# A change to a kernel

A Trainium2 kernel in Tile for eight cores. Each change is traced through the code before it is run; then its result is given, and at the end why.

## The reference

~~~python
import numpy as np
import jax
import jax.numpy as jnp
def _softmax(x, axis=-1):
    return jax.nn.softmax(x, axis=axis)
def _gelu(x):
    return jax.nn.gelu(x, approximate=True)
def _silu(x):
    return jax.nn.silu(x)
def _sigmoid(x):
    return jax.nn.sigmoid(x)
def _layernorm(x, axis=-1, eps=1e-05):
    m = jnp.mean(x, axis=axis, keepdims=True)
    v = jnp.var(x, axis=axis, keepdims=True)
    return (x - m) / jnp.sqrt(v + eps)
def _scatter_add(tgt, idx, src, axis=0):
    return tgt.at[idx].add(src)
def _segment_sum(src, seg, n):
    return jax.ops.segment_sum(src, seg, n)
kernel_name = 'mk_seq_postln_d1_jaxref_r8_642313'
def setup_float32(seed: int=0):
    np.random.seed(seed)
    _w = jnp.asarray
    def _L0_attn_setup():
        import jax, jax.numpy as jnp
        import numpy as np
        D_MODEL = 128
        NUM_HEADS = 16
        HEAD_DIM = D_MODEL // NUM_HEADS
        ALPHA = 1.0
        key = jax.random.key(0)
        ks = jax.random.split(key, 9)
        B, T, D = (2, 256, D_MODEL)
        s = 1.0 / np.sqrt(D)
        inp = {'x': jax.random.normal(ks[0], (B, T, D), dtype=jnp.float32), 'Wq': jax.random.uniform(ks[1], (D, D), jnp.float32, -s, s), 'bq': jax.random.uniform(ks[2], (D,), jnp.float32, -s, s), 'Wk': jax.random.uniform(ks[3], (D, D), jnp.float32, -s, s), 'bk': jax.random.uniform(ks[4], (D,), jnp.float32, -s, s), 'Wv': jax.random.uniform(ks[5], (D, D), jnp.float32, -s, s), 'bv': jax.random.uniform(ks[6], (D,), jnp.float32, -s, s), 'Wo': jax.random.uniform(ks[7], (D, D), jnp.float32, -s, s), 'bo': jax.random.uniform(ks[8], (D,), jnp.float32, -s, s)}
        return inp
    _L0_attn_in = _L0_attn_setup()
    def _L0_ffn_setup():
        import jax, jax.numpy as jnp
        import numpy as np
        D_IN, D_HID = (128, 512)
        def _ternary(key, shape):
            return jax.random.randint(key, shape, -1, 2).astype(jnp.float32)
        def _tlin(x, w, s):
            return jnp.einsum('bsi,oi->bso', x, w) * s
        key = jax.random.key(0)
        ks = jax.random.split(key, 12)
        inv = lambda fan: 1.0 / np.sqrt(fan).astype(np.float32)
        return {'x': jax.random.normal(ks[0], (4, 256, D_IN), dtype=jnp.float32), 'w1_w': _ternary(ks[1], (D_HID, D_IN)), 'w1_s': jax.random.uniform(ks[2], (D_HID,), dtype=jnp.float32) * inv(D_IN), 'w2_w': _ternary(ks[3], (D_HID, D_IN)), 'w2_s': jax.random.uniform(ks[4], (D_HID,), dtype=jnp.float32) * inv(D_IN), 'h1_w': _ternary(ks[5], (D_HID, D_HID)), 'h1_s': jax.random.uniform(ks[6], (D_HID,), dtype=jnp.float32) * inv(D_HID), 'h2_w': _ternary(ks[7], (D_HID, D_HID)), 'h2_s': jax.random.uniform(ks[8], (D_HID,), dtype=jnp.float32) * inv(D_HID), 'w3_w': _ternary(ks[9], (D_IN, D_HID)), 'w3_s': jax.random.uniform(ks[10], (D_IN,), dtype=jnp.float32) * inv(D_HID)}
    _L0_ffn_in = _L0_ffn_setup()
    _d = {'L0_attn_x': _L0_attn_in['x'], 'L0_attn_Wq': _L0_attn_in['Wq'], 'L0_attn_bq': _L0_attn_in['bq'], 'L0_attn_Wk': _L0_attn_in['Wk'], 'L0_attn_bk': _L0_attn_in['bk'], 'L0_attn_Wv': _L0_attn_in['Wv'], 'L0_attn_bv': _L0_attn_in['bv'], 'L0_attn_Wo': _L0_attn_in['Wo'], 'L0_attn_bo': _L0_attn_in['bo'], 'L0_ffn_w1_w': _L0_ffn_in['w1_w'], 'L0_ffn_w1_s': _L0_ffn_in['w1_s'], 'L0_ffn_w2_w': _L0_ffn_in['w2_w'], 'L0_ffn_w2_s': _L0_ffn_in['w2_s'], 'L0_ffn_h1_w': _L0_ffn_in['h1_w'], 'L0_ffn_h1_s': _L0_ffn_in['h1_s'], 'L0_ffn_h2_w': _L0_ffn_in['h2_w'], 'L0_ffn_h2_s': _L0_ffn_in['h2_s'], 'L0_ffn_w3_w': _L0_ffn_in['w3_w'], 'L0_ffn_w3_s': _L0_ffn_in['w3_s']}
    _x0 = _d['L0_attn_x']
    _d['L0_attn_x'] = jax.random.normal(jax.random.fold_in(jax.random.key(0), 1), (32, 256, 128), dtype=_x0.dtype)
    del _x0
    return _d
def reference_float32(L0_attn_x, L0_attn_Wq, L0_attn_bq, L0_attn_Wk, L0_attn_bk, L0_attn_Wv, L0_attn_bv, L0_attn_Wo, L0_attn_bo, L0_ffn_w1_w, L0_ffn_w1_s, L0_ffn_w2_w, L0_ffn_w2_s, L0_ffn_h1_w, L0_ffn_h1_s, L0_ffn_h2_w, L0_ffn_h2_s, L0_ffn_w3_w, L0_ffn_w3_s):
    def _L0_attn_ref(x, Wq, bq, Wk, bk, Wv, bv, Wo, bo):
        import jax, jax.numpy as jnp
        import numpy as np
        D_MODEL = 128
        NUM_HEADS = 16
        HEAD_DIM = D_MODEL // NUM_HEADS
        ALPHA = 1.0
        B, T, D = x.shape
        H, hd = (NUM_HEADS, HEAD_DIM)
        def split_heads(y):
            return y.reshape(B, T, H, hd).transpose(0, 2, 1, 3)
        Q = split_heads(x @ Wq.T + bq)
        K = split_heads(x @ Wk.T + bk)
        V = split_heads(x @ Wv.T + bv)
        scores = jnp.einsum('bhid,bhjd->bhij', Q, K) / jnp.sqrt(jnp.float32(hd))
        t = jnp.arange(T)
        delta = t[:, None] - t[None, :]
        causal_mask = delta < 0
        decay = jnp.where(causal_mask, 0.0, -delta.astype(jnp.float32) ** ALPHA)
        scores = jnp.where(causal_mask, -jnp.inf, scores) + decay
        attn = jax.nn.softmax(scores, axis=-1)
        out = jnp.einsum('bhij,bhjd->bhid', attn, V)
        out = out.transpose(0, 2, 1, 3).reshape(B, T, D)
        return out @ Wo.T + bo
    def _L0_ffn_ref(x, w1_w, w1_s, w2_w, w2_s, h1_w, h1_s, h2_w, h2_s, w3_w, w3_s):
        import jax, jax.numpy as jnp
        import numpy as np
        D_IN, D_HID = (128, 512)
        def _ternary(key, shape):
            return jax.random.randint(key, shape, -1, 2).astype(jnp.float32)
        def _tlin(x, w, s):
            return jnp.einsum('bsi,oi->bso', x, w) * s
        h = jax.nn.silu(_tlin(x, w1_w, w1_s)) * _tlin(x, w2_w, w2_s)
        h = jax.nn.gelu(_tlin(h, h1_w, h1_s), approximate=False)
        h = jax.nn.gelu(_tlin(h, h2_w, h2_s), approximate=False)
        return _tlin(h, w3_w, w3_s)
    x = L0_attn_x
    x = _layernorm(x + _L0_attn_ref(x, L0_attn_Wq, L0_attn_bq, L0_attn_Wk, L0_attn_bk, L0_attn_Wv, L0_attn_bv, L0_attn_Wo, L0_attn_bo), axis=-1)
    x = _layernorm(x + _L0_ffn_ref(x, L0_ffn_w1_w, L0_ffn_w1_s, L0_ffn_w2_w, L0_ffn_w2_s, L0_ffn_h1_w, L0_ffn_h1_s, L0_ffn_h2_w, L0_ffn_h2_s, L0_ffn_w3_w, L0_ffn_w3_s), axis=-1)
    return x
_drawn_inputs = setup_float32
def setup_float32(seed=0):
    import zlib
    import numpy as np
    out = dict(_drawn_inputs(seed))
    spreads = {}
    factors = {'L0_attn_bq': 8.0,
     'L0_attn_bk': 8.0,
     'L0_ffn_w1_w': 8.0,
     'L0_ffn_w1_s': 8.0,
     'L0_ffn_w2_w': 8.0,
     'L0_ffn_w2_s': 8.0,
     'L0_ffn_h1_w': 8.0,
     'L0_ffn_h1_s': 8.0,
     'L0_ffn_h2_w': 8.0,
     'L0_ffn_h2_s': 8.0,
     'L0_ffn_w3_w': 8.0,
     'L0_ffn_w3_s': 8.0}
    for name, (base, spread) in spreads.items():
        noise = np.random.default_rng([zlib.crc32(name.encode()), seed]).standard_normal(out[name].shape)
        drawn = base * np.exp(spread * noise) if base else spread * noise
        out[name] = jnp.asarray(drawn.astype(out[name].dtype))
    for name, factor in factors.items():
        out[name] = (out[name] * factor).astype(out[name].dtype)
    return out
def setup_inputs():
    return {k: jnp.asarray(v).astype(jnp.bfloat16) for k, v in setup_float32(0).items()}
def reference(**inputs):
    out = reference_float32(**{k: v.astype(jnp.float32) for k, v in inputs.items()})
    return jax.tree.map(lambda v: v.astype(jnp.bfloat16), out)
~~~

## The kernel

This version passes the check below. Lines that stand in the diff are not repeated here, as marked.

~~~python
# ... lines 1 to 3 stand in the diff
import concourse.tile as tile
from concourse import mybir
BF = mybir.dt.bfloat16
F32 = mybir.dt.float32
# ... lines 8 to 14 stand in the diff
    ident = np.eye(128, dtype=np.float32)
    cen = ident - 1.0 / 128.0
    place = np.zeros((128, 2, 128), np.float32)
    for g in range(2):
        for r in range(4):
            for c in range(16):
                place[64 * g + 16 * r + c, g, 32 * r + c] = 1.0
    pos = np.arange(256, dtype=np.float32)
    xq = np.zeros((128, 256), np.float32)
    xk = np.zeros((128, 256), np.float32)
    for r in range(4):
        xq[32 * r + 16] = 1.0
        xk[32 * r + 16] = pos
        xq[32 * r + 17] = -pos
        xk[32 * r + 17] = 1.0
    msk = np.zeros((128, 2), np.float32)
# ... lines 31 to 299 stand in the diff
~~~

## The check

Each version is built for the chip and then run in the instruction-level simulator with its race detector on. The run must end, and the outputs must be finite and agree with the reference within bounds. A version can fail by a data race, a semaphore race, a deadlock, NaN or inf, wrong values, a read of memory that it has not written, or a refusal by the build. The simulator fills memory that was never written with NaN and refuses most reads of bytes that still belong to an earlier tile. Tile gives a tile its slot at its first write; tiles of one tag take their slots in the order in which the code first writes them, while other ready work may be reordered; a deadlock over slots is found when the kernel is built.

## Change 1, to the kernel above

~~~diff
--- before.py
+++ after.py
@@ -1,3 +1,4 @@
+import contextlib
 import numpy as np
 import ml_dtypes
 import concourse.bass as bass
@@ -8,7 +9,9 @@
 ACTF = mybir.ActivationFunctionType
 ALU = mybir.AluOpType
 AX = mybir.AxisListType
+ENG = mybir.EngineType
 R8 = [list(range(8))]
+ISQ = float(1.0 / np.sqrt(8.0))
 def input_shard_spec():
     return {}
 def _consts():
@@ -31,269 +34,296 @@
     for r in range(4):
         msk[32 * r:32 * r + 8, 0] = 1.0
         msk[32 * r + 8:32 * r + 16, 1] = 1.0
-    out = np.concatenate([ident, cen, place.reshape(128, 256), xq, xk, msk], axis=1)
+    causal = np.where((np.arange(128) % 64)[:, None] <= np.arange(64)[None, :], 3e38, 0.0)
+    out = np.concatenate([ident, cen, place.reshape(128, 256), msk, xq, xk, causal], axis=1)
     return np.ascontiguousarray(out.astype(ml_dtypes.bfloat16))
 def kernel(tc, ins, outs):
     nc = tc.nc
     out = outs[0]
     cdram = nc.inline_tensor(_consts(), name="kconsts")
-    NC = 128 + 128 + 256 + 256 + 256 + 2
+    CA = 514
+    CB = 576
     pid = nc.sync.partition_id()
-    import contextlib
     with contextlib.ExitStack() as st:
         cp = st.enter_context(tc.sbuf_pool(name="const", bufs=1))
         wp = st.enter_context(tc.sbuf_pool(name="work", bufs=2))
-        ep = st.enter_context(tc.sbuf_pool(name="exp", bufs=4))
-        pb = st.enter_context(tc.psum_pool(name="pbig", bufs=3))
+        ep = st.enter_context(tc.sbuf_pool(name="exp", bufs=6))
+        pb = st.enter_context(tc.psum_pool(name="pbig", bufs=2))
+        pa = st.enter_context(tc.psum_pool(name="pacc", bufs=1))
         ps = st.enter_context(tc.psum_pool(name="psml", bufs=2))
         def big(name):
             return pb.tile([128, 2, 512], F32, name=name, tag="big")
         def sml(shape, dt, name):
             return ps.tile(shape, dt, name=name, tag="sml")
         x = ins["L0_attn_x"]
-        cst = cp.tile([128, NC], BF, name="cst")
-        nc.scalar.dma_start(out=cst[:], in_=cdram[:, :])
-        xs = cp.tile([128, 8, 128], BF, name="xs")
-        nc.sync.dma_start(
-            out=xs[:],
-            in_=x[bass.ds(pid * 4, 4), :, :].rearrange("b (t p) d -> p (b t) d", p=128))
+        xT = cp.tile([128, 1024], BF, name="xT")
+        for hf in range(2):
+            nc.sync.dma_start_transpose(
+                out=xT[:, 512 * hf:512 * hf + 512].rearrange("p (o c) -> p o c", o=1),
+                in_=x[bass.ds(pid * 4 + 2 * hf, 2), :, :].rearrange("b t d -> (b t) d"))
+        ca = cp.tile([128, CA], BF, name="ca")
+        cb = cp.tile([128, CB], BF, name="cb")
         wqkvo = cp.tile([128, 4, 128], BF, name="wqkvo")
-        bias = cp.tile([128, 4], BF, name="bias")
+        nc.scalar.dma_start(out=ca[:], in_=cdram[:, 0:CA])
         for i, n in enumerate(["q", "k", "v", "o"]):
             nc.scalar.dma_start(out=wqkvo[:, i], in_=ins["L0_attn_W" + n][:, :])
+        vec = cp.tile([32, 128], BF, name="vec")
+        nc.gpsimd.memset(vec[:], 0.0)
         for i, n in enumerate(["q", "k", "v", "o"]):
-            nc.gpsimd.dma_start(out=bias[:, i:i + 1], in_=ins["L0_attn_b" + n][:].rearrange("(p o) -> p o", o=1))
-        w12 = cp.tile([128, 2, 4, 128], BF, name="w12")
-        h12 = cp.tile([128, 2, 4, 512], BF, name="h12")
+            nc.gpsimd.dma_start(out=vec[i:i + 1], in_=ins["L0_attn_b" + n][:].rearrange("(o p) -> o p", o=1))
+        nc.gpsimd.dma_start(out=cb[:], in_=cdram[:, CA:CA + CB])
+        nc.gpsimd.dma_start(out=vec[4:5], in_=ins["L0_ffn_w3_s"][:].rearrange("(o p) -> o p", o=1))
+        for i, n in enumerate(["w1", "w2", "h1", "h2"]):
+            nc.gpsimd.dma_start(out=vec[5 + 4 * i:9 + 4 * i], in_=ins[f"L0_ffn_{n}_s"][:].rearrange("(b p) -> b p", p=128))
+        w12T = cp.tile([128, 2, 512], BF, name="w12T")
+        h12T = cp.tile([128, 2, 4, 512], BF, name="h12T")
         w3 = cp.tile([128, 512], BF, name="w3")
-        sc = cp.tile([128, 4, 4], BF, name="sc")
-        s3 = cp.tile([128, 1], BF, name="s3")
         for i in range(2):
-            nc.sync.dma_start(out=w12[:, i], in_=ins[f"L0_ffn_w{i+1}_w"][:, :].rearrange("(b p) i -> p b i", p=128))
+            nc.sync.dma_start_transpose(out=w12T[:, i:i + 1], in_=ins[f"L0_ffn_w{i+1}_w"][:, :])
         for i in range(2):
-            nc.sync.dma_start(out=h12[:, i], in_=ins[f"L0_ffn_h{i+1}_w"][:, :].rearrange("(b p) i -> p b i", p=128))
+            nc.sync.dma_start_transpose(out=h12T[:, i], in_=ins[f"L0_ffn_h{i+1}_w"][:, :])
         nc.sync.dma_start(out=w3[:], in_=ins["L0_ffn_w3_w"][:, :])
-        for i, n in enumerate(["w1", "w2", "h1", "h2"]):
-            nc.gpsimd.dma_start(out=sc[:, i], in_=ins[f"L0_ffn_{n}_s"][:].rearrange("(b p) -> p b", p=128))
-        nc.gpsimd.dma_start(out=s3[:], in_=ins["L0_ffn_w3_s"][:].rearrange("(p o) -> p o", o=1))
-        ident = cst[:, 0:128]
-        cen = cst[:, 128:256]
-        place = cst[:, 256:512].rearrange("p (g c) -> p g c", g=2)
-        xq = cst[:, 512:768]
-        xk = cst[:, 768:1024]
-        msk = cst[:, 1024:1026]
+        ident = ca[:, 0:128]
+        cen = ca[:, 128:256]
+        place = ca[:, 256:512].rearrange("p (g c) -> p g c", g=2)
+        msk = ca[:, 512:514]
+        xq = cb[:, 0:256]
+        xk = cb[:, 256:512]
+        causal = cb[:, 512:576]
+        warm = cp.tile([128, 1], F32, name="warm")
+        nc.vector.memset(warm[:], 0.0)
+        nc.scalar.activation(warm[:], warm[:], ACTF.Exp)
+        VZ = cp.tile([128, 8, 4, 160], BF, name="VZ")
+        nc.vector.memset(VZ[:, 0:4], 0.0)
+        nc.gpsimd.memset(VZ[:, 4:8], 0.0)
+        OZ = cp.tile([128, 160], BF, name="OZ")
+        nc.vector.memset(OZ[:], 0.0)
+        nc.vector.memset(OZ[:].rearrange("p (k c) -> p k c", c=40)[:, :, 0:8], 1.0)
+        mhalf = cp.tile([128, 8], F32, name="mhalf")
+        nc.gpsimd.memset(mhalf[:], -0.5)
+        ZZ = cp.tile([128, 2, 64], BF, name="ZZ")
+        nc.vector.memset(ZZ[:], 0.0)
         wqT = cp.tile([128, 2, 128], BF, name="wqT")
         wkT = cp.tile([128, 2, 128], BF, name="wkT")
         wvT = cp.tile([128, 128], BF, name="wvT")
+        woT = cp.tile([128, 128], BF, name="woT")
         woC = cp.tile([128, 128], BF, name="woC")
-        pw = big("pw")
-        nc.tensor.matmul(pw[:, 0, 0:256], lhsT=wqkvo[:, 0], rhs=place[:], start=True, stop=True)
-        nc.tensor.matmul(pw[:, 0, 256:512], lhsT=wqkvo[:, 1], rhs=place[:], start=True, stop=True)
-        nc.tensor.matmul(pw[:, 1, 0:128], lhsT=wqkvo[:, 2], rhs=ident, start=True, stop=True)
-        nc.tensor.matmul(pw[:, 1, 128:256], lhsT=wqkvo[:, 3], rhs=cen, start=True, stop=True)
-        for g in range(2):
-            nc.tensor.matmul(pw[:, 1, 256 + g:257 + g], lhsT=place[:, g], rhs=bias[:, 0:1], start=True, stop=True)
-            nc.tensor.matmul(pw[:, 1, 258 + g:259 + g], lhsT=place[:, g], rhs=bias[:, 1:2], start=True, stop=True)
-        nc.vector.tensor_copy(wqT[:].rearrange("p g c -> p (g c)"), pw[:, 0, 0:256])
-        nc.vector.tensor_copy(wkT[:].rearrange("p g c -> p (g c)"), pw[:, 0, 256:512])
-        nc.vector.tensor_copy(wvT[:], pw[:, 1, 0:128])
-        nc.vector.tensor_copy(woC[:], pw[:, 1, 128:256])
-        bqk = cp.tile([128, 4], F32, name="bqk")
-        nc.vector.tensor_copy(bqk[:], pw[:, 1, 256:260])
-        ISQ = float(1.0 / np.sqrt(8.0))
+        cols = cp.tile([128, 32], F32, name="cols")
+        colb = cp.tile([128, 4], BF, name="colb")
+        bo = cp.tile([128, 1], F32, name="bo")
+        xTb = cp.tile([128, 1024], BF, name="xTb")
+        cens3 = cp.tile([128, 128], BF, name="cens3")
+        w3C = cp.tile([128, 4, 128], BF, name="w3C")
         mskf = cp.tile([128, 2], F32, name="mskf")
-        nc.vector.tensor_copy(mskf[:], msk)
         bqs = cp.tile([128, 2], F32, name="bqs")
-        nc.vector.tensor_scalar(bqs[:], bqk[:, 0:2], ISQ, None, op0=ALU.mult)
         bks = cp.tile([128, 2, 2], F32, name="bks")
-        for g in range(2):
-            nc.vector.tensor_tensor(bks[:, g], mskf[:], bqk[:, 2 + g:3 + g].to_broadcast([128, 2]), op=ALU.mult)
         QB = cp.tile([128, 2, 256], F32, name="QB")
         KB = cp.tile([128, 2, 2, 256], F32, name="KB")
-        for g in range(2):
-            nc.vector.tensor_scalar(QB[:, g], xq, bqs[:, g:g + 1], None, op0=ALU.add)
-            for v in range(2):
-                nc.vector.tensor_scalar(KB[:, g, v], xk, bks[:, g, v:v + 1], None, op0=ALU.add)
-        xT = cp.tile([128, 8, 128], BF, name="xT")
-        xTb = cp.tile([128, 8, 128], BF, name="xTb")
-        for hh in range(2):
-            px = sml([128, 4, 128], BF, "px")
-            for t in range(4):
-                nc.tensor.transpose(px[:, t], xs[:, 4 * hh + t], ident)
-            nc.vector.tensor_copy(xT[:, 4 * hh:4 * hh + 4], px[:])
-            nc.gpsimd.tensor_scalar(xTb[:, 4 * hh:4 * hh + 4], xT[:, 4 * hh:4 * hh + 4], bias[:, 3:4], None, op0=ALU.add)
-        diag = cp.tile([128, 4, 4, 128], BF, name="diag")
-        for i in range(4):
-            for b in range(4):
-                nc.gpsimd.tensor_scalar(diag[:, i, b], ident, sc[:, i, b:b + 1], None, op0=ALU.mult)
-        cens3 = cp.tile([128, 128], BF, name="cens3")
-        nc.gpsimd.tensor_scalar(cens3[:], cen, s3[:], None, op0=ALU.mult)
-        w12T = cp.tile([128, 2, 4, 128], BF, name="w12T")
-        h12T = cp.tile([128, 2, 4, 4, 128], BF, name="h12T")
-        w3C = cp.tile([128, 4, 128], BF, name="w3C")
-        def prep_w12():
-            p = big("pwf")
-            for i in range(2):
-                for b in range(4):
-                    nc.tensor.matmul(p[:, i, b * 128:(b + 1) * 128], lhsT=w12[:, i, b], rhs=diag[:, i, b], start=True, stop=True)
-            nc.vector.tensor_copy(w12T[:].rearrange("p i b c -> p i (b c)"), p[:])
-        def prep_h(i, half):
-            p = big("pwf")
-            for kk in range(2):
-                k = 2 * half + kk
-                for b in range(4):
-                    nc.tensor.matmul(p[:, kk, b * 128:(b + 1) * 128], lhsT=h12[:, i, b, k * 128:(k + 1) * 128], rhs=diag[:, 2 + i, b], start=True, stop=True)
-            nc.vector.tensor_copy(h12T[:, i, 2 * half:2 * half + 2].rearrange("p k b c -> p k (b c)"), p[:])
-        def prep_w3():
-            p = big("pwf")
-            for k in range(4):
-                nc.tensor.matmul(p[:, 0, k * 128:(k + 1) * 128], lhsT=w3[:, k * 128:(k + 1) * 128], rhs=cens3[:], start=True, stop=True)
-            nc.vector.tensor_copy(w3C[:].rearrange("p k c -> p (k c)"), p[:, 0])
-        V = cp.tile([128, 8, 16, 9], BF, name="V")
-        nc.gpsimd.memset(V[:, :, :, 8:9], 1.0)
-        VM = cp.tile([128, 4, 16, 2, 9], BF, name="VM")
-        nc.gpsimd.memset(VM[:], 0.0)
-        nc.gpsimd.memset(VM[0:64, :, :, 0, 8:9], 1.0)
-        nc.gpsimd.memset(VM[64:128, :, :, 1, 8:9], 1.0)
-        mhalf = cp.tile([128, 8], F32, name="mhalf")
-        nc.gpsimd.memset(mhalf[:], -0.5)
         QT = cp.tile([128, 2, 4, 256], BF, name="QT")
         KT = cp.tile([128, 2, 2, 4, 256], BF, name="KT")
-        attn = cp.tile([128, 8, 128], BF, name="attn")
-        attnT = cp.tile([128, 8, 128], BF, name="attnT")
+        attnT = cp.tile([128, 1024], BF, name="attnT")
         xn = cp.tile([128, 8, 128], BF, name="xn")
-        xnT = cp.tile([128, 8, 128], BF, name="xnT")
-        y = cp.tile([128, 8, 128], BF, name="y")
-        every = cp.tile([128, 8, 8, 128], BF, name="every")
-        def qkv(hf):
-            xh = xT[:, 4 * hf:4 * hf + 4].rearrange("p t c -> p (t c)")
+        xnT = cp.tile([128, 1024], BF, name="xnT")
+        y = cp.tile([128, 2, 512], BF, name="y")
+        every = cp.tile([128, 2, 8, 512], BF, name="every")
+        def prep_attn():
+            p0 = sml([128, 512], F32, "p0")
+            nc.tensor.matmul(p0[:, 0:256], lhsT=wqkvo[:, 0], rhs=place[:], start=True, stop=True)
+            nc.tensor.matmul(p0[:, 256:512], lhsT=wqkvo[:, 1], rhs=place[:], start=True, stop=True)
+            nc.vector.tensor_copy(wqT[:].rearrange("p g c -> p (g c)"), p0[:, 0:256])
+            nc.vector.tensor_copy(wkT[:].rearrange("p g c -> p (g c)"), p0[:, 256:512])
+            p1 = sml([128, 512], F32, "p1")
+            nc.tensor.matmul(p1[:, 0:32], lhsT=vec[:], rhs=ident[0:32, 0:32], start=True, stop=True)
+            nc.vector.tensor_copy(cols[:], p1[:, 0:32])
+            nc.vector.tensor_copy(colb[:], p1[:, 0:4])
             for g in range(2):
-                p = big("pqk")
-                nc.tensor.matmul(p[:, 0], lhsT=wqT[:, g], rhs=xh, start=True, stop=True)
-                nc.tensor.matmul(p[:, 1], lhsT=wkT[:, g], rhs=xh, start=True, stop=True)
-                nc.vector.scalar_tensor_tensor(
-                    QT[:, g, 2 * hf:2 * hf + 2], p[:, 0].rearrange("p (b c) -> p b c", b=2), ISQ,
-                    QB[:, g:g + 1].to_broadcast([128, 2, 256]), op0=ALU.mult, op1=ALU.add)
+                nc.tensor.matmul(p1[:, 32 + g:33 + g], lhsT=place[:, g], rhs=colb[:, 0:1], start=True, stop=True)
+                nc.tensor.matmul(p1[:, 34 + g:35 + g], lhsT=place[:, g], rhs=colb[:, 1:2], start=True, stop=True)
+            nc.vector.tensor_copy(mskf[:], msk)
+            nc.vector.tensor_scalar(bqs[:], p1[:, 32:34], ISQ, None, op0=ALU.mult)
+            for g in range(2):
+                nc.vector.tensor_tensor(bks[:, g], mskf[:], p1[:, 34 + g:35 + g].to_broadcast([128, 2]), op=ALU.mult)
+            for g in range(2):
+                nc.vector.tensor_scalar(QB[:, g], xq, bqs[:, g:g + 1], None, op0=ALU.add)
                 for v in range(2):
-                    nc.vector.scalar_tensor_tensor(
-                        KT[:, g, v, 2 * hf:2 * hf + 2], p[:, 1].rearrange("p (b c) -> p b c", b=2), mskf[:, v:v + 1],
-                        KB[:, g, v:v + 1].to_broadcast([128, 2, 256]), op0=ALU.mult, op1=ALU.add)
+                    nc.vector.tensor_scalar(KB[:, g, v], xk, bks[:, g, v:v + 1], None, op0=ALU.add)
+        def prep_vo():
+            p2 = sml([128, 512], F32, "p2")
+            wop = cp.tile([128, 128], BF, name="wop")
+            nc.gpsimd.tensor_copy(wop[:].rearrange("p (c k d) -> p c k d", k=4, c=4), wqkvo[:, 3].rearrange("p (k c d) -> p c k d", k=4, c=4))
+            nc.tensor.matmul(p2[:, 0:128], lhsT=wqkvo[:, 2], rhs=ident, start=True, stop=True)
+            nc.scalar.activation(wvT[:], p2[:, 0:128], ACTF.Copy)
+            nc.tensor.matmul(p2[:, 128:256], lhsT=wqkvo[:, 3], rhs=ident, start=True, stop=True)
+            nc.tensor.matmul(p2[:, 256:384], lhsT=wop[:], rhs=cen, start=True, stop=True)
+            nc.scalar.activation(woT[:], p2[:, 128:256], ACTF.Copy)
+            nc.scalar.activation(woC[:], p2[:, 256:384], ACTF.Copy)
+        def prep_bo():
+            p3 = sml([128, 512], F32, "p3")
+            nc.tensor.matmul(p3[:, 0:1], lhsT=woT[:], rhs=colb[:, 2:3], start=True, stop=True)
+            nc.vector.tensor_tensor(bo[:], cols[:, 3:4], p3[:, 0:1], op=ALU.add)
+            nc.vector.tensor_scalar(xTb[:], xT[:], bo[:], None, op0=ALU.add)
+        def prep_w3():
+            nc.vector.tensor_scalar(cens3[:], cen, cols[:, 4:5], None, op0=ALU.mult)
+            p = sml([128, 512], F32, "pw3")
+            for k in range(4):
+                nc.tensor.matmul(p[:, k * 128:(k + 1) * 128], lhsT=w3[:, k * 128:(k + 1) * 128], rhs=cens3[:], start=True, stop=True)
+            nc.vector.tensor_copy(w3C[:].rearrange("p k c -> p (k c)"), p[:])
+        def proj_q(hf, g):
+            p = sml([128, 2, 256], F32, "pq")
+            nc.tensor.matmul(p[:], lhsT=wqT[:, g], rhs=xT[:, 512 * hf:512 * hf + 512], start=True, stop=True)
+            nc.vector.scalar_tensor_tensor(QT[:, g, 2 * hf:2 * hf + 2], p[:], ISQ, QB[:, g:g + 1].to_broadcast([128, 2, 256]), op0=ALU.mult, op1=ALU.add)
+        def proj_k(hf, g):
+            p = sml([128, 2, 256], F32, "pk")
+            nc.tensor.matmul(p[:], lhsT=wkT[:, g], rhs=xT[:, 512 * hf:512 * hf + 512], start=True, stop=True)
+            for v in range(2):
+                nc.vector.scalar_tensor_tensor(KT[:, g, v, 2 * hf:2 * hf + 2], p[:], mskf[:, v:v + 1], KB[:, g, v:v + 1].to_broadcast([128, 2, 256]), op0=ALU.mult, op1=ALU.add)
+        def proj_v(hf):
             p = sml([128, 4, 128], F32, "pv")
             for t in range(4):
+                c0 = 512 * hf + 128 * t
                 if t % 2 == 0:
-                    nc.tensor.matmul(p[:, t], lhsT=xT[:, 4 * hf + t], rhs=wvT[:], start=True, stop=True)
+                    nc.tensor.matmul(p[:, t], lhsT=xT[:, c0:c0 + 128], rhs=wvT[:], start=True, stop=True)
                 else:
-                    nc.tensor.matmul(p[0:64, t], lhsT=xT[:, 4 * hf + t, 64:128], rhs=wvT[:], start=True, stop=True)
-                    nc.tensor.matmul(p[64:128, t], lhsT=xT[:, 4 * hf + t, 0:64], rhs=wvT[:], start=True, stop=True)
-            nc.vector.tensor_copy(V[:, 4 * hf:4 * hf + 4, :, 0:8], p[:].rearrange("p t (h d) -> p t h d", h=16))
-            for bb in range(2):
-                b = 2 * hf + bb
-                nc.gpsimd.tensor_copy(VM[0:64, b, :, 0, 0:8], V[0:64, 2 * b, :, 0:8])
-                nc.gpsimd.tensor_copy(VM[64:128, b, :, 1, 0:8], V[64:128, 2 * b + 1, :, 0:8])
-        def attention(b):
-            Es = []
-            for g in range(2):
-                for r in range(4):
-                    s = big("s")
-                    e = ep.tile([128, 2, 320], BF, name="e", tag="e", bufs=10)
+                    nc.tensor.matmul(p[0:64, t], lhsT=xT[:, c0 + 64:c0 + 128], rhs=wvT[:], start=True, stop=True)
+                    nc.tensor.matmul(p[64:128, t], lhsT=xT[:, c0:c0 + 64], rhs=wvT[:], start=True, stop=True)
+            for t in range(4):
+                dst = VZ[:, 4 * hf + t].rearrange("p c (k e) -> p c k e", e=40)[:, :, :, 0:8]
+                src = p[:, t].rearrange("p (k c d) -> p c k d", k=4, c=4)
+                if hf == 0:
+                    nc.scalar.activation(dst, src, ACTF.Copy)
+                else:
+                    nc.vector.tensor_copy(dst, src)
+        Es = {}
+        acc = {}
+        def qk(n):
+            b, k, v = n // 8, (n // 2) % 4, n % 2
+            g, rp = k // 2, k % 2
+            s = big("s")
+            e = ep.tile([128, 2, 5, 64], BF, name="e", tag="e")
+            for (o0, j, c0, i0, w) in ((0, 0, 0, 0, 128), (64, 1, 128, 64, 192), (0, 3, 128, 192, 64), (64, 2, 0, 128, 128), (0, 0, 192, 128, 128)):
+                for bb in range(2):
+                    r = 2 * rp + bb
                     rr = slice(32 * r, 32 * r + 32)
-                    for v in range(2):
-                        k, q = KT[rr, g, v, b], QT[rr, g, b]
-                        for (o0, j, c0, i0, n) in ((0, 3, 0, 192, 64), (0, 0, 64, 0, 256), (64, 2, 0, 192, 64), (64, 2, 64, 128, 64), (64, 1, 128, 64, 192)):
-                            nc.tensor.matmul(s[o0:o0 + 64, v, c0:c0 + n], lhsT=k[:, 64 * j:64 * j + 64], rhs=q[:, i0:i0 + n], start=True, stop=True, tile_position=(32 * r, o0))
-                    nc.scalar.activation(e[:], s[:, :, 0:320], ACTF.Exp)
-                    for o0 in (0, 64):
-                        es = e[o0:o0 + 64, :, o0:o0 + 128].rearrange("p h (k c) -> p h k c", k=2)
-                        nc.gpsimd.affine_select(es, es, pattern=[[0, 2], [0, 2], [1, 64]], compare_op=ALU.is_ge, fill=0.0, base=0, channel_multiplier=-1)
-                    Es.append(e)
-            po = sml([128, 2, 16, 9], F32, "po")
-            for h in range(16):
-                e = Es[h // 2][:, h % 2]
-                v01, v32 = V[:, 2 * b, h], V[:, 2 * b + 1, h]
-                nc.tensor.matmul(po[0:64, :, h], lhsT=e[:, 64:128], rhs=VM[:, b, h], start=True, stop=False, skip_group_check=True)
-                nc.tensor.matmul(po[64:128, 0, h], lhsT=e[:, 128:192], rhs=v01, start=True, stop=True, skip_group_check=True)
-                nc.tensor.matmul(po[64:128, 1, h], lhsT=e[:, 0:64], rhs=v32, start=False, stop=False, skip_group_check=True)
-                nc.tensor.matmul(po[:, 1, h], lhsT=e[:, 192:320], rhs=v01, start=False, stop=True, skip_group_check=True)
-            rc = wp.tile([128, 32, 1], F32, name="rc")
-            pov = po[:].rearrange("p t h d -> p (t h) d")
-            nc.vector.reciprocal(rc[:], pov[:, :, 8:9])
-            nc.vector.tensor_tensor(attn[:, 2 * b:2 * b + 2].rearrange("p t (h d) -> p (t h) d", h=16), pov[:, :, 0:8], rc[:].to_broadcast([128, 32, 8]), op=ALU.mult)
-        S128 = float(np.sqrt(128.0))
+                    nc.tensor.matmul(s[o0:o0 + 64, bb, c0:c0 + w], lhsT=KT[rr, g, v, b, 64 * j:64 * j + 64], rhs=QT[rr, g, b, i0:i0 + w], start=True, stop=True, tile_position=(32 * r, o0))
+            nc.scalar.activation(e[:].rearrange("p h k c -> p h (k c)"), s[:, :, 0:320], ACTF.Exp)
+            em = e[:, :, 0:3:2, :]
+            mb = causal.rearrange("p (a c) -> p a c", a=1).rearrange("p (x a) c -> p x a c", x=1).to_broadcast([128, 2, 2, 64])
+            nc.vector.tensor_tensor(em, em, mb, op=ALU.min)
+            Es[n] = e
+        def av(q):
+            b, k = q // 4, q % 4
+            if k == 0:
+                acc[b] = (pa.tile([128, 2, 256], F32, name="accT", tag="accT"), pa.tile([128, 2, 256], F32, name="accB", tag="accB"))
+            aT, aB = acc[b]
+            if k == 0:
+                for c in range(4):
+                    nc.tensor.matmul(aB[32 * c:32 * c + 32, :, 0:64], lhsT=ZZ[64:128, 0, 0:32], rhs=ZZ[64:128], start=True, stop=True, tile_position=(64, 32 * c), skip_group_check=True)
+            for u in range(2):
+                for (o0, t, c0, i0, w) in ((0, 0, 0, 0, 128), (64, 0, 128, 64, 192), (0, 0, 192, 128, 128), (64, 1, 0, 128, 128), (0, 1, 128, 192, 64)):
+                    dst = aT if o0 == 0 else aB
+                    for c in range(4):
+                        bb, v = c // 2, c % 2
+                        e = Es[2 * q + v][o0:o0 + 64, bb].rearrange("p k c -> p (k c)")
+                        l = VZ[o0:o0 + 64, 2 * b + t, c, 32 * k:32 * k + 32] if u == 0 else OZ[o0:o0 + 64, 32 * k:32 * k + 32]
+                        nc.tensor.matmul(dst[32 * c:32 * c + 32, u, i0:i0 + w], lhsT=l, rhs=e[:, c0:c0 + w], start=(k == 0 and t == 0), stop=(k == 3), tile_position=(o0, 32 * c), skip_group_check=True)
         def ln(pr, dst, n):
-            sq = wp.tile([128, n, 128], F32, name="sq")
+            sq = wp.tile([128, n, 128], BF, name="sq")
             ss = wp.tile([128, n], F32, name="ss")
             rs = wp.tile([128, n, 1], F32, name="rs")
-            nc.scalar.activation(sq[:], pr, ACTF.Square)
-            nc.vector.tensor_reduce(ss[:], sq[:], axis=AX.X, op=ALU.add)
-            nc.gpsimd.tensor_scalar(ss[:], ss[:], 1.0 / 128.0, 1e-5, op0=ALU.mult, op1=ALU.add)
+            for t in range(n):
+                nc.scalar.activation(sq[:, t], pr[:, t], ACTF.Square, scale=float(1.0 / np.sqrt(128.0)), accum_out=ss[:, t:t + 1])
+            nc.gpsimd.tensor_scalar(ss[:], ss[:], 1e-5, None, op0=ALU.add)
             nc.gpsimd.tensor_tensor(rs[:, :, 0], ss[:], mhalf[:, 0:n], op=ALU.pow)
             nc.vector.tensor_tensor(dst, pr, rs[:].to_broadcast([128, n, 128]), op=ALU.mult)
-        def post_attn(b):
+        def norm(b):
+            aT, aB = acc[b]
+            u = wp.tile([128, 2, 256], F32, name="u")
+            uB = wp.tile([128, 2, 256], F32, name="uB")
+            rc = wp.tile([128, 256], F32, name="rc")
+            nc.vector.tensor_copy(uB[:], aB[:])
+            nc.vector.tensor_tensor(u[:], aT[:], uB[:], op=ALU.add)
+            nc.vector.reciprocal(rc[:], u[:, 1])
+            nc.vector.tensor_tensor(attnT[:, 256 * b:256 * b + 256], u[:, 0], rc[:], op=ALU.mult)
+        def post1(b):
+            pr = sml([128, 2, 128], F32, "pr")
+            for t in range(2):
+                c = slice(256 * b + 128 * t, 256 * b + 128 * t + 128)
+                nc.tensor.matmul(pr[:, t], lhsT=xTb[:, c], rhs=cen, start=True, stop=False)
+                nc.tensor.matmul(pr[:, t], lhsT=attnT[:, c], rhs=woC[:], start=False, stop=True)
+            ln(pr[:], xn[:, 2 * b:2 * b + 2], 2)
+        def post2(b):
             pt = sml([128, 2, 128], BF, "pt")
             for t in range(2):
-                nc.tensor.transpose(pt[:, t], attn[:, 2 * b + t], ident)
-            nc.vector.tensor_scalar(attnT[:, 2 * b:2 * b + 2], pt[:], bias[:, 2:3], None, op0=ALU.add)
-            pr = sml([128, 2, 128], F32, "pr")
-            for t in range(2):
-                nc.tensor.matmul(pr[:, t], lhsT=xTb[:, 2 * b + t], rhs=cen, start=True, stop=False)
-                nc.tensor.matmul(pr[:, t], lhsT=attnT[:, 2 * b + t], rhs=woC[:], start=False, stop=True)
-            ln(pr[:], xn[:, 2 * b:2 * b + 2], 2)
-            pt2 = sml([128, 2, 128], BF, "pt2")
-            for t in range(2):
-                nc.tensor.transpose(pt2[:, t], xn[:, 2 * b + t], ident)
-            nc.vector.tensor_copy(xnT[:, 2 * b:2 * b + 2], pt2[:])
-        def ffn(hf):
-            xh = xnT[:, 4 * hf:4 * hf + 4].rearrange("p t c -> p (t c)")
-            g1 = wp.tile([128, 4, 512], BF, name="g1")
+                nc.tensor.transpose(pt[:, t], xn[:, 2 * b + t], ident)
+            nc.vector.tensor_copy(xnT[:, 256 * b:256 * b + 256], pt[:].rearrange("p t c -> p (t c)"))
+        g1s = [cp.tile([128, 4, 512], BF, name=f"g1_{i}") for i in range(2)]
+        g2s = [cp.tile([128, 4, 512], BF, name=f"g2_{i}") for i in range(2)]
+        g3s = [cp.tile([128, 4, 512], BF, name=f"g3_{i}") for i in range(2)]
+        def ffn1(hf, m):
+            xh = xnT[:, 512 * hf:512 * hf + 512]
+            p = big("pf1")
+            nc.tensor.matmul(p[:, 0], lhsT=w12T[:, 0, 128 * m:128 * m + 128], rhs=xh, start=True, stop=True)
+            nc.tensor.matmul(p[:, 1], lhsT=w12T[:, 1, 128 * m:128 * m + 128], rhs=xh, start=True, stop=True)
+            sl = wp.tile([128, 512], BF, name="sl", bufs=3)
+            nc.scalar.activation(sl[:], p[:, 0], ACTF.Silu, scale=cols[:, 5 + m:6 + m])
+            nc.vector.scalar_tensor_tensor(g1s[hf][:, m], p[:, 1], cols[:, 9 + m:10 + m], sl[:], op0=ALU.mult, op1=ALU.mult)
+        def ffn2(hf, i, m):
+            src, dst = ((g1s, g2s), (g2s, g3s))[i]
+            p = sml([128, 512], F32, "pf2") if m % 2 else big("pf2b")[:, 0]
+            for k in range(4):
+                nc.tensor.matmul(p[:], lhsT=h12T[:, i, k, 128 * m:128 * m + 128], rhs=src[hf][:, k], start=(k == 0), stop=(k == 3))
+            nc.scalar.activation(dst[hf][:, m], p[:], ACTF.Gelu, scale=cols[:, 13 + 4 * i + m:14 + 4 * i + m])
+        def ffn3(hf):
+            pr = sml([128, 4, 128], F32, "pr2")
+            xv = xnT[:, 512 * hf:512 * hf + 512].rearrange("p (c t) -> p t c", t=4)
+            for t in range(4):
+                nc.tensor.matmul(pr[:, t], lhsT=xv[:, t], rhs=cen, start=True, stop=False)
+                for k in range(4):
+                    nc.tensor.matmul(pr[:, t], lhsT=g3s[hf][:, k].rearrange("p (c t) -> p t c", t=4)[:, t], rhs=w3C[:, k], start=False, stop=(k == 3))
+            ln(pr[:], y[:, hf].rearrange("p (t c) -> p t c", t=4), 4)
+        of = out[:, :, :].rearrange("(r h b) (p t) d -> h b p r (t d)", r=8, h=2, t=4)
+        def send(hf):
+            with tc.collective(replica_groups=R8, shared_outs=[every[:, hf]], sems=1) as cc:
+                (recv,) = cc.sems
+                cc.remote_dma_broadcast_einops(every[:, hf], y[:, hf], remote_sem=recv, repeat="R p f -> S p R f")
+                cc.wait_inc(recv, 16, acquire=[every[:, hf]])
+            for b in range(2):
+                eng = nc.sync if b == 0 else nc.scalar
+                eng.dma_start(out=of[hf, b], in_=every[64 * b:64 * b + 64, hf])
+        with tc.manual_schedule(engines={ENG.PE}):
+            prep_attn()
+            proj_q(0, 0)
+            proj_k(0, 0)
+            prep_vo()
+            qk(0)
+            qk(1)
+            proj_v(0)
+            proj_q(0, 1)
+            proj_k(0, 1)
+            fill = {1: [prep_bo], 2: [lambda: proj_q(1, 0)], 3: [lambda: proj_k(1, 0)],
+                    4: [lambda: proj_q(1, 1)], 5: [lambda: proj_k(1, 1), lambda: post1(0)],
+                    6: [lambda: proj_v(1), lambda: post2(0)], 7: [prep_w3],
+                    9: [lambda: post1(1)], 10: [lambda: post2(1)],
+                    13: [lambda: post1(2)], 14: [lambda: post2(2)]}
+            for q in range(16):
+                for n in (2 * q + 2, 2 * q + 3):
+                    if n < 32:
+                        qk(n)
+                av(q)
+                if q % 4 == 3:
+                    norm(q // 4)
+                for f in fill.get(q, []):
+                    f()
             for m in range(4):
-                p = big("pf1")
-                nc.tensor.matmul(p[:, 0], lhsT=w12T[:, 0, m], rhs=xh, start=True, stop=True)
-                nc.tensor.matmul(p[:, 1], lhsT=w12T[:, 1, m], rhs=xh, start=True, stop=True)
-                sl = wp.tile([128, 512], BF, name="sl", bufs=3)
-                nc.scalar.activation(sl[:], p[:, 0], ACTF.Silu)
-                nc.vector.tensor_tensor(g1[:, m], p[:, 1], sl[:], op=ALU.mult)
-            src = g1
-            for i in range(2):
-                dst = wp.tile([128, 4, 512], BF, name=f"gg{i}")
-                for m2 in range(2):
-                    p = big("pf2")
-                    for mm in range(2):
-                        m = 2 * m2 + mm
-                        for k in range(4):
-                            nc.tensor.matmul(p[:, mm], lhsT=h12T[:, i, k, m], rhs=src[:, k], start=(k == 0), stop=(k == 3))
-                    nc.scalar.activation(dst[:, 2 * m2:2 * m2 + 2], p[:], ACTF.Gelu)
-                src = dst
-            for t2 in range(2):
-                pr = sml([128, 2, 128], F32, "pr2")
-                for tt in range(2):
-                    t = 2 * t2 + tt
-                    nc.tensor.matmul(pr[:, tt], lhsT=xnT[:, 4 * hf + t], rhs=cen, start=True, stop=False)
-                    for k in range(4):
-                        nc.tensor.matmul(pr[:, tt], lhsT=src[:, k, t * 128:(t + 1) * 128], rhs=w3C[:, k], start=False, stop=(k == 3))
-                ln(pr[:], y[:, 4 * hf + 2 * t2:4 * hf + 2 * t2 + 2], 2)
-        qkv(0)
-        attention(0)
-        prep_w12()
-        attention(1)
-        post_attn(0)
-        prep_h(0, 0)
-        prep_h(0, 1)
-        qkv(1)
-        attention(2)
-        post_attn(1)
-        prep_h(1, 0)
-        prep_h(1, 1)
-        prep_w3()
-        attention(3)
-        post_attn(2)
-        post_attn(3)
-        ffn(0)
-        ffn(1)
-        with tc.collective(replica_groups=R8, shared_outs=[every[:]], sems=1) as cc:
-            (recv,) = cc.sems
-            cc.remote_dma_broadcast_einops(every[:].rearrange("p r t d -> p r (t d)"), y[:].rearrange("p t d -> p (t d)"), remote_sem=recv, repeat="R p f -> S p R f")
-            cc.wait_inc(recv, 16, acquire=[every[:]])
-        of = out[:, :, :].rearrange("(r b) (t p) d -> r p (b t) d", r=8, p=128)
-        for r in range(8):
-            eng = nc.sync if r % 2 == 0 else nc.scalar
-            eng.dma_start(out=of[r], in_=every[:, r])
+                ffn1(0, m)
+            post1(3)
+            post2(3)
+            for m in range(4):
+                ffn1(1, m)
+            for hf in range(2):
+                for i in range(2):
+                    for m in range(4):
+                        ffn2(hf, i, m)
+                ffn3(hf)
+        for hf in range(2):
+            send(hf)
~~~

### Trace

1. Hunks in order.
 - Imports, `ENG`, `ISQ`; constants reordered as ident, cen, place, msk | xq, xk, causal (514 and 576 columns, tiles `ca`, `cb`).
 - Pools: `pbig` 2 bufs, new `pacc` 1 buf (tags `accT`, `accB`), `psml` 2, `e` 6.
 - Loads: x, w1, w2, h1, h2 through `dma_start_transpose` on sync; biases and scales as rows of `vec`.
 - New tiles VZ, OZ, ZZ, mhalf; the preparation is split into `prep_*` and `proj_*`.
 - Attention: `qk`, `av`, `norm` replace `attention`; output is transposed and denominators come from `OZ`.
 - Layernorm through `accum_out`; the FFN scales of w1, h1 and h2 move into activations; two collectives; PE in manual order.

2. PSUM space. A `big` tile is two banks, times 2 bufs: 4. `accT` and `accB` are [128,2,256] F32, 2 KiB, one bank each: 2. `sml` is one bank times 2: 2. The sum is 8 of 8 banks, so space holds.

3. Are all bytes of `vec` written before the transpose matmul? The memset covers 32 rows, and the DMAs fill rows 0-3, 4, and 5-20. `p1[:, 0:32]` then yields bq..bo in columns 0-3, w3_s in 4, w1 at 5, w2 at 9, h1 at 13, h2 at 17. `cols[:, 5 + m:6 + m]`, `9 + m` and `13 + 4 * i + m` match.

4. Does `qk` write all 320 columns that Exp reads? Rows 0-63: 0:128, 128:192, 192:320. Rows 64-127: 128:320 and 0:128. Both are full. Diagonal blocks sit at 0 and 2 in both halves (j=0 and j=3 above, j=2 and j=1 below), which is what `e[:, :, 0:3:2, :]` masks. Row tiles r = 2rp and 2rp+1 write different banks (`s[..., bb, ...]`), so different row tiles do not share a bank there.

5. Heads and slots. The head written by `qk` is 8g+4rp+2bb+v = 4k+c with c = 2bb+v; VZ's `(k c d)` view and `wop` use the same order. In the loop, trip q issues `qk(2q+2)`, `qk(2q+3)`, then `av(q)`: four `e` tiles are live at most, against 6. `acc[1]` is first written in `av(4)`, after `norm(0)` is issued at q=3, and `norm(0)` waits only on earlier matmuls. `proj_q(1,0)` to `proj_k(1,1)` are at q=2..5, and `qk(16)` is at q=7. No slot cycle appears.

6. How do the four k passes of `av` combine? `VZ[..., 32 * k:32 * k + 32]` with data at 40k..40k+7 has its 8 nonzero columns at offset 8k, zeros elsewhere; `OZ` likewise with ones. So each pass writes 32 output rows per quadrant, eight meaningful and 24 zero, and the merge depends entirely on accumulation across k.

7. What do the written-bits do? The flag is `start=(k == 0 and t == 0)`. The Trainium skill's PSUM page states that a first matmul clears the bits of the whole 2 KiB bank over the quadrants it writes, whichever bytes it names; a later matmul without the flag overwrites where the bit is clear. The old code needed that rule: `po[64:128, 1, h]` was written with `start=False` after only `po[64:128, 0, h]` had started, in a recycled slot.

8. Run b=0, k=0, quadrant c=0 of `aT` (one bank; u=0 in columns 0-255, u=1 in 256-511).
 - u=0: columns 0:128, start: clears, writes, sets 0:128.
 - u=0: columns 128:256, start: clears the bank, sets 128:256 only.
 - u=0, t=1: columns 192:256, no start: adds. Correct so far.
 - u=1: columns 0:128, start: clears again; all u=0 bits are now clear.
 - u=1: columns 128:256, start: clears; only u=1 128:256 stays set. t=1 adds there.
 The data survive, but after pass k=0 the bits are clear for u=0 everywhere and for u=1 columns 0:128.

9. Pass k=1 has no start. u=0 columns 0:128 meet clear bits and overwrite. The k=1 weights are zero for rows 0-7 of the quadrant, so the k=0 head's numerators there become 0 instead of being kept. For u=1 columns 0:128, `OZ` slice 32:64 is nonzero only at rows 8-15, so rows 0-7 of the denominator also become 0. Passes k=2 and k=3 add 0 to these rows.

10. Does `aB` rescue columns 0:64? Nothing but the `ZZ` matmul writes them: the tuples with o0=64 write 64:256 and 128:256. `ZZ` left 0 there in both u, and later clears touch bits, not data. So `nc.vector.tensor_tensor(u[:], aT[:], uB[:], op=ALU.add)` gives exactly 0 for the denominator at rows 32c..32c+7, queries 0-63.

11. Then `nc.vector.reciprocal(rc[:], u[:, 1])` takes 1/0, which is inf, and `u[:, 0]` times `rc` is 0 × inf = NaN in `attnT`. `post1` feeds `attnT` as lhsT against `woC`, so every output of those tokens becomes NaN. Is the order on PE fixed? The manual schedule and in-order matmuls make it so; the loss does not depend on timing. `skip_group_check=True` only bears on a check; the Trainium skill does not say more about it.

12. The remaining places, briefly. `aT` is written only by row tile 0 and `aB` only by row tile 64, so row tiles do not meet in a bank. In `norm` only one PSUM input stands in each instruction. The transposes are all on the sync queue, one stream, with bf16 data and 128-multiple sizes. The transposes feed the projections and FFN, so they land before either `send` broadcasts its `y`. In `ffn3`, `pr` groups for each t finish before the next t starts, so bank-wide clears do no harm there.

13. Weighing: the repeated starts in `av` drop the k=0 heads on every schedule; for queries 0-63 that gives a zero denominator, so the first visible effect should be inf in `rc` and NaN in `attnT`, before finite wrong values in other columns can be compared. No build refusal, race or deadlock was found ahead of it. The forecast is NaN or inf.

Verdict before the run: it produces NaN or inf (chance of passing: 8 in 100).

### Result

The version produced NaN or inf.

~~~text
concourse.bass_interp.WorkerFailure: Worker process crashed during simulation: 1 (exit code 1), 2 (exit code 1), 3 (exit code 1), 4 (exit code 1), 5 (exit code 1), 6 (exit code 1), 7 (exit code 1), 8 (exit code 1)
Worker 1 raised bass_rust.NonfiniteError: rc_561 has 2048 nonfinite elements, 6.25%
(The other workers' errors are in this exception's `raised`, and on stderr.)
~~~

## Trying a fix

Steps 8 to 11 found it. The 2048 elements of `rc_561` are 4 quadrants × 8 rows × 64 queries, 6.25% of 128 × 256. Each `aT` quadrant needs one opening start; `ZZ` already opens `aB`, so its repeated starts, which lose numerators too, must go.

~~~diff
--- before.py
+++ after.py
@@ -226,5 +226,5 @@
                         e = Es[2 * q + v][o0:o0 + 64, bb].rearrange("p k c -> p (k c)")
                         l = VZ[o0:o0 + 64, 2 * b + t, c, 32 * k:32 * k + 32] if u == 0 else OZ[o0:o0 + 64, 32 * k:32 * k + 32]
-                        nc.tensor.matmul(dst[32 * c:32 * c + 32, u, i0:i0 + w], lhsT=l, rhs=e[:, c0:c0 + w], start=(k == 0 and t == 0), stop=(k == 3), tile_position=(o0, 32 * c), skip_group_check=True)
+                        nc.tensor.matmul(dst[32 * c:32 * c + 32, u, i0:i0 + w], lhsT=l, rhs=e[:, c0:c0 + w], start=(k == 0 and u == 0 and o0 == 0 and c0 == 0), stop=(k == 3), tile_position=(o0, 32 * c), skip_group_check=True)
         def ln(pr, dst, n):
             sq = wp.tile([128, n, 128], BF, name="sq")
~~~

The `u == 0`, `c0 == 0` matmul now clears each `aT` quadrant once, and `ZZ` does so for `aB`. Other first writes meet clear bits and overwrite; all later ones add, so four k passes survive. No tile, slot or instruction is added. The remaining risk is a fault in the FFN or the two collectives that the early NaN hid; head order, masks and output layout agree on recount, so passing is likely. Chance of passing: 83 in 100.

The patched version passed the check.

The run confirms that one opening start per quadrant of `accT`, with `ZZ` opening `accB`, brings the outputs within bounds, and that the FFN and both collectives, which the early stop had hidden, pass in the simulator; the patched version was not run on a chip. The patch cures the fault and takes back no other part of the change. The other accumulating groups, in `post1`, `ffn2` and `ffn3`, finish before the next start in their bank and need no mending.

## Why change 1 failed

The deciding rule is the Trainium skill's PSUM page: a matmul that starts a group clears the written-bits of the whole 2 KiB bank on its quadrants, and a later matmul without the flag overwrites where the bit is clear. Before the change, each head's columns of `po` were finished before the next head's start, so no cleared bit was needed again. A chip would be harmed too: the same page measured this clearing on trn2, with wrong numbers and no error raised (this kernel not run there).

The trace in hindsight. One detail is false: step 1 lists `mhalf` among the new tiles, but the earlier version has the same tile and memset, which the diff only moves; nothing rested on it. Steps 8 to 10 decided it and hold. The NaN in `attnT` that step 11 adds was not seen, since the simulator stopped at `rc`. The first result settles that the build accepted the pools, operands and `skip_group_check=True`. The places that step 12 goes through stand unchanged in the patched version, which passed. No step rested on left-out lines.

To carry over. When several column ranges of one PSUM bank accumulate across an outer loop on the same quadrants, list the written-bits after every starting matmul of the first pass; after the first matmul issued there, another may start only when every range opened before it has finished.
